# A change to a kernel

A Trainium2 kernel in raw Bass. Each change is traced through the code before it is run; then its result is given, and at the end why.

## The inputs

From the reference program:

~~~python
kernel_name = 'mk_conv_attn_hybrid_d2_conv_nchw128_r4_524494'
~~~

The reference program's inputs, by name, type and shape:

~~~text
x: float32 [8, 32, 16, 16]
L0_conv_w_off: float32 [18, 32, 3, 3]
L0_conv_b_off: float32 [18]
L0_conv_w_dcn: float32 [32, 32, 3, 3]
L1_attn_v_matrix: float32 [4, 8, 1, 32, 32]
L1_attn_q_matrix: float32 [4, 8, 1, 32, 32]
L1_ffn_gate_w: float32 [16, 32]
L1_ffn_gate_b: float32 [16]
L1_ffn_weight1: float32 [16, 33, 128]
L1_ffn_weight2: float32 [16, 129, 32]
~~~

## The kernel

This version passes the check below. Parts that the changes do not touch are left out, as marked.

~~~python
from contextlib import ExitStack
import numpy as np
import concourse.bass as bass
from concourse import mybir
F32 = mybir.dt.float32
ACT = mybir.ActivationFunctionType
ALU = mybir.AluOpType
AX = mybir.AxisListType
B, C, H, W = 8, 32, 16, 16
T = H * W
TAPS, KS = 9, 3
LAYERS, HEADS = 4, 8
E, HID, TOPK = 16, 128, 8
EPS = 1e-5
P = 128
GB = P // C
G = B // GB
PAIRS = GB // 2
BR = 4
BLOCKS = H // BR
BP = BR * W
UNITS = PAIRS * BLOCKS
WR = P // W
DENSE_ROWS = (0, WR)
LOCAL_ROWS = tuple(min(max(BR * j - 2, 0), H - WR) for j in range(BLOCKS))
NW = len(LOCAL_ROWS)
OC = 2 * TAPS
HATS = {"local": 4, "dense": 2}
RING = 3
# ... lines 30 to 54 left out
FIRST = ("identity", "pick_offsets")
def build(nc, ap):
# ... lines 57 to 59 left out
    with ExitStack() as ctx:
        def sb(name, shape):
            return ctx.enter_context(nc.sbuf_tensor(name, shape, F32))
        def sem(name):
            return ctx.enter_context(nc.semaphore(name))
        table = sb("table", [P, all_w])
        at = {}
# ... lines 67 to 70 left out
        ident = at["identity"]
        same_image3 = at["same_image"].rearrange("p (b c) -> p b c", b=GB)
# ... lines 73 to 78 left out
        v_t = sb("v_t", [P, LAYERS, 2, C])
        gate_w = sb("gate_w", [P, G, P])
        gate_c = sb("gate_c", [P, G, P])
# ... lines 82 to 98 left out
        is_far = ctx.enter_context(nc.sbuf_tensor("is_far", [1, 1], mybir.dt.int32))
        hat_y = sb("hat_y", [P, G, UNITS * TAPS * H])
        hat_x = sb("hat_x", [P, G, UNITS * TAPS * W])
        hats = sb("hats", [P, 2 * TAPS * T])
        wts = sb("wts", [P, 2, BLOCKS * TAPS * 2 * P])
        samp = sb("samp", [P, 2, 2, T])
        samp8 = sb("samp8", [P, T])
# ... lines 106 to 108 left out
        ln_r = sb("ln_r", [P, 2, G, GB])
        ln_rep = sb("ln_rep", [P, 2, E, G, GB])
        z_t = [[sb(f"z_t{n}_{g}", [P, 2, P]) for g in range(G)] for n in range(2)]
        z = [sb(f"z{g}", [P, T]) for g in range(G)]
        gram = [sb(f"gram{g}", [P, P]) for g in range(G)]
        qg = [sb(f"qg{g}", [P, HEADS * C]) for g in range(G)]
        step = [sb(f"step{g}", [P, P]) for g in range(G)]
        step_c = [sb(f"step_c{g}", [P, P]) for g in range(G)]
        ga = [sb(f"ga{g}", [P, P]) for g in range(G)]
        x2 = [sb(f"x2_{g}", [P, T]) for g in range(G)]
        raw = sb("raw", [P, T])
        logit = sb("logit", [P, T])
        logit_r = sb("logit_r", [P, T])
        top = sb("top", [P, TOPK])
        neg_max = sb("neg_max", [P, 2])
# ... lines 124 to 127 left out
        route_t = sb("route_t", [P, 2, P])
        pool_d = sb("pool_d", [P, GB, G * E])
        pool_e = sb("pool_e", [P, E, B])
        hid_d = sb("hid_d", [P, 4, 4 * 5 * B])
        ex_d = sb("ex_d", [P, B, C])
        y = [sb(f"y{g}", [P, T]) for g in range(G)]
        bank = [ctx.enter_context(nc.psum_tensor(f"bank{i}", [P, 512], F32)) for i in range(8)]
        ring = bank[:RING]
        smp_ps = [bank[3], bank[4]]
        s8_ps = bank[5]
        conv_ps = bank[6]
        tok_ps = [bank[7], bank[6]]
        ch_ps = [bank[3], bank[2]]
        chain_ps = [bank[0], bank[1]]
        raw_ps = bank[0]
        scale_ps = bank[1]
        route_ps = [bank[1], bank[5]]
        pool_ps = bank[4]
        y_ps = [bank[3], bank[2]]
        warm_ps = bank[7]
        s = {n: sem(n) for n in (
            "x0_in", "x1_in", "tab0_in", "tab1_in", "woff_in", "wk_in", "qv_in", "ffn_in",
            "warm_set", "hid_set", "eps_set", "pad_set", "gn_var", "gn_std", "pad_done", "gn_done", "off_mm", "off_done", "gnt_mm",
            "gnt_done", "offt_mm", "offt_done", "dist_x", "abs_x", "hat_x", "dist_y", "abs_y", "hat_y", "near_n",
            "near_mm", "near_done", "prod", "tr_bank", "evac", "smp_mm", "smp0_done", "smp1_done",
            "s8_done", "conv_mm", "co_mm", "x1_done",
            "gate_mm", "gate_done", "raw_mm", "raw_done", "recip_done", "scale_rep", "scale_mm", "logit_done", "top_done", "prob_done", "route_done", "rt_mm", "rt_done",
            "pl_mm", "pl_done", "sp_mm", "sp_done", "hid_mm", "hid_done", "ex_mm", "ex_done",
            "y_mm", "y_done", "y1_done", "out_done", "vector_op", "act_table")}
        for n in ("ln_mm", "ln_sq", "ln_var", "ln_std", "zt_done", "z_tr", "z_done", "gram_mm", "gram_done",
                  "qg_mm", "qg_done", "step_mm", "step_done", "comp_done", "ga_mm", "ga_done",
                  "move_mm", "move_done", "next_mm", "att_mm", "x2_done"):
            s[n] = [sem(f"{n}{g}") for g in range(G)]
        block = ctx.enter_context(nc.Block())
        def windows(mode, j):
            return (j,) if mode == "local" else (0, NW - 1)
        def hats_of(mode, u):
            size = TAPS * P * len(windows(mode, 0))
            at_u = u % HATS[mode] * size
            return hats[:, at_u:at_u + size]
        def banks(mode, n, j):
            nw = len(windows(mode, 0))
            return n * TAPS * nw * BLOCKS // 4 + -(-TAPS * nw * (j + 1) // 4)
        PN = G * PAIRS
        U = PN * BLOCKS
        @block.sync
        def _(sp):
# ... lines 175 to 181 left out
            sp.dma_start(q_t[:], ap["q_t"]).then_inc(s["qv_in"], 16)
            sp.dma_start(v_t[:], ap["v_t"]).then_inc(s["qv_in"], 16)
            sp.dma_start(gate_w[:], ap["gate_w"]).then_inc(s["ffn_in"], 16)
            sp.dma_start(gate_b[:], ap["gate_b"]).then_inc(s["ffn_in"], 16)
            sp.dma_start(w1[:], ap["w1"]).then_inc(s["ffn_in"], 16)
# ... lines 187 to 192 left out
        FFN_IN = 16 * 6
        PARTS = ((0, (0,)), (0, (1,)), (1, (0, 1)))
        def part_of(buf, k):
            g, pairs = PARTS[k]
            size = BLOCKS * TAPS * W
            return buf[:, g, pairs[0] * size:(pairs[-1] + 1) * size]
        def distance_x(eng, k):
            g, pairs = PARTS[k]
            n = len(pairs) * BLOCKS
            o = off_t[:, g, pairs[0] * BLOCKS * TAPS:(pairs[-1] + 1) * BLOCKS * TAPS, 1]
            eng.tensor_tensor(
                part_of(hat_x, k).rearrange("p (u n) -> p u n", u=n).rearrange("p u (k q) -> p u k q", k=TAPS),
                at["dx_base"].rearrange("p (k q) -> p k q", k=TAPS).unsqueeze(1).broadcast_to([P, n, TAPS, W]),
                o.rearrange("p (u k) -> p u k", k=TAPS).unsqueeze(3).broadcast_to([P, n, TAPS, W]),
                ALU.add).then_inc(s["dist_x"], 1)
        def distance_y(eng, k):
            g, pairs = PARTS[k]
            n = len(pairs)
            o = off_t[:, g, pairs[0] * BLOCKS * TAPS:(pairs[-1] + 1) * BLOCKS * TAPS, 0]
            eng.tensor_tensor(
                part_of(hat_y, k).rearrange("p (r n) -> p r n", r=n).rearrange("p r (u q) -> p r u q", q=H),
                at["dy_base"].rearrange("p (u q) -> p u q", q=H).unsqueeze(1).broadcast_to([P, n, BLOCKS * TAPS, H]),
                o.rearrange("p (r u) -> p r u", r=n).unsqueeze(3).broadcast_to([P, n, BLOCKS * TAPS, H]),
                ALU.add).then_inc(s["dist_y"], 1)
# ... lines 217 to 231 left out
        def _(dve):
            count = [0]
            def link(ins):
                count[0] += 1
                ins.then_inc(s["vector_op"], 1)
                dve.wait_ge(s["vector_op"], count[0])
            def issue(ins):
                count[0] += 1
                ins.then_inc(s["vector_op"], 1)
                return count[0]
            def group_norm(g):
                dve.wait_ge(s["x0_in"] if g == 0 else s["x1_in"], 16)
                link(dve.bn_stats(gn_stats[:, g, :], x_in[g][:]))
                r = gn_r
                dve.bn_aggr(gn_mv[:, g, :], gn_stats[:, g, :]).then_inc(s["gn_var"], 1)
                dve.wait_ge(s["gn_std"], g + 1)
                link(dve.reciprocal(r[:, g, 4:5], r[:, g, 1:2]))
                dve.wait_ge(s["pad_set"], g + 1)
                dve.tensor_scalar(gn_pad[g][:, 1:H + 1, 1:W + 1], x_in[g][:].rearrange("p (h w) -> p h w", h=H),
                                  gn_mv[:, g, 0:1], r[:, g, 4:5], ALU.subtract, ALU.mult).then_inc(s["pad_done"], 1)
            def largest(g):
                dve.wait_ge(s["off_done"], g + 1)
                link(dve.tensor_reduce(near_max[:, g:g + 1], off[g][:], AX.X, ALU.max, apply_absolute_value=True))
            def count_near():
                dve.tensor_scalar(near_max[:], near_max[:], 1.0, 0.0, ALU.is_le, ALU.add,
                                  accum_out=near_n[:]).then_inc(s["near_n"], 1)
            def decide():
                dve.wait_ge(s["near_mm"], 1)
                dve.tensor_scalar(is_far[:], bank[6][0:1, 0:1], float(G * GB * TAPS), None,
                                  ALU.is_lt).then_inc(s["near_done"], 1)
            def hat(buf, k, absd, done):
                dve.wait_ge(s[absd], k + 1)
                d = part_of(buf, k)
                dve.tensor_scalar(d, d, 1.0, 1.0, ALU.min, ALU.subtract).then_inc(s[done], 1)
            def product(mode, u):
                nr, g, v = WR if mode == "local" else H, u // UNITS, u % UNITS
                if u in (0, BLOCKS, UNITS):
                    part = (0, BLOCKS, UNITS).index(u)
                    dve.wait_ge(s["hat_x"], part + 1)
                    dve.wait_ge(s["hat_y"], part + 1)
                old = u - HATS[mode]
                if old >= 0:
                    dve.wait_ge(s["tr_bank"], banks(mode, old // BLOCKS, old % BLOCKS))
                r0 = LOCAL_ROWS[v % BLOCKS] if mode == "local" else 0
                hy = hat_y[:, g, v * TAPS * H:(v + 1) * TAPS * H].rearrange("p (k q) -> p k q", k=TAPS)[:, :, r0:r0 + nr]
                hx = hat_x[:, g, v * TAPS * W:(v + 1) * TAPS * W].rearrange("p (k q) -> p k q", k=TAPS)
                out = hats_of(mode, u).rearrange("p (k m) -> p k m", k=TAPS).rearrange("p k (r q) -> p k r q", q=W)
                for taps in ((slice(0, 4), slice(4, TAPS)) if u == 0 else (slice(0, TAPS),)):
                    n = taps.stop - taps.start
                    dve.tensor_tensor(out[:, taps], hy[:, taps].unsqueeze(3).broadcast_to([P, n, nr, W]),
                                      hx[:, taps].unsqueeze(2).broadcast_to([P, n, nr, W]),
                                      ALU.mult).then_inc(s["prod"], 1)
            def sampled(n):
                dve.wait_ge(s["smp_mm"], n + 1)
                if n >= 1:
                    dve.wait_ge(s["conv_mm"], n)
                dve.tensor_copy(samp[:, 0].rearrange("p k t -> p (k t)"), smp_ps[0][:]).then_inc(s["smp0_done"], 1)
            def x1_sum(g):
                dve.wait_ge(s["co_mm"], g + 1)
                dve.tensor_tensor(x1[g][:], conv_ps[:, 0:T], x_in[g][:], ALU.add).then_inc(s["x1_done"], 1)
            def convolve(mode):
                for u in range(U):
                    product(mode, u)
                    n, j = divmod(u, BLOCKS)
                    if j == 2 and n >= 1:
                        sampled(n - 1)
                    if u == 2:
                        hat(hat_x, 1, "abs_x", "hat_x")
                    if u == 3:
                        hat(hat_y, 1, "abs_y", "hat_y")
                    if u == BLOCKS + 1:
                        hat(hat_x, 2, "abs_x", "hat_x")
                    if u == BLOCKS + 3:
                        hat(hat_y, 2, "abs_y", "hat_y")
                    if u == UNITS + 3:
                        x1_sum(0)
                    if u == UNITS + 6:
                        ln_variance(0, 0)
                    if u == UNITS + 7:
                        ln_scale(0)
                gram_copy(0)
                sampled(PN - 1)
                x1_sum(G - 1)
            seg = lambda a: a.rearrange("p (s c) -> p s c", c=C)
            def ln_variance(n, g):
                st = lambda k: ln_s[:, n, k, g, :]
                dve.wait_ge(s["ln_sq"][g], n + 1)
                dve.tensor_reduce(st(1), seg(ln_sq[g][:]), AX.X, ALU.add).then_inc(s["ln_var"][g], 1)
            def ln_scale(g):
                st = lambda k: ln_s[:, 0, k, g, :]
                dve.wait_ge(s["ln_std"][g], 1)
                link(dve.reciprocal(st(6), st(3)))
                dve.tensor_tensor(seg(z_t[0][g][:].rearrange("p h q -> p (h q)")), seg(tok_ps[g][:, 0:T]),
                                  st(6).unsqueeze(2).broadcast_to([P, 2 * GB, C]), ALU.mult).then_inc(s["zt_done"][g], 1)
            def token_scale(g):
                dve.wait_ge(s["ln_std"][g], 2)
                dve.reciprocal(ln_r[:, :, g, :], ln_s[:, 1, 3, g, :].rearrange("p (h b) -> p h b", h=2)).then_inc(s["recip_done"], 1)
                dve.wait_ge(s["recip_done"], g + 1)
                for h in range(2):
                    dve.tensor_copy(ln_rep[:, h, :, g, :], ln_r[:, h, g, :].unsqueeze(1).broadcast_to([P, E, GB])).then_inc(s["scale_rep"], 1)
                dve.tensor_tensor(z_t[1][g][:].rearrange("p h (b c) -> p h b c", b=GB),
                                  tok_ps[g][:, 0:T].rearrange("p (h b c) -> p h b c", h=2, b=GB),
                                  ln_r[:, :, g, :].unsqueeze(3).broadcast_to([P, 2, GB, C]),
                                  ALU.mult).then_inc(s["zt_done"][g], 1)
            def gram_copy(g):
                dve.wait_ge(s["gram_mm"][g], 1)
                dve.tensor_copy(gram[g][:], tok_ps[g][:, 2 * P:3 * P]).then_inc(s["gram_done"][g], 1)
            def chain_step(l, g):
                dve.wait_ge(s["step_mm"][g], l + 1)
                dve.scalar_tensor_tensor(out=step[g][:].rearrange("p (b c) -> p b c", b=GB),
                                         in0=chain_ps[g][:, T:T + C].unsqueeze(1).broadcast_to([P, GB, C]),
                                         scalar=1.0 / (T * HEADS), in1=same_image3, op0=ALU.mult,
                                         op1=ALU.mult).then_inc(s["step_done"][g], 1)
                if l < LAYERS - 1:
                    dve.tensor_scalar(step_c[g][:].rearrange("p (b c) -> p b c", b=GB),
                                      chain_ps[g][:, T:T + C].unsqueeze(1).broadcast_to([P, GB, C]),
                                      1.0 / (T * HEADS), None, ALU.mult).then_inc(s["comp_done"][g], 1)
            def chain_gram(l, g):
                dve.wait_ge(s["ga_mm"][g], l + 1)
                dve.tensor_tensor(ga[g][:], chain_ps[g][:, T + C:T + C + P], at["same_image"],
                                  ALU.mult).then_inc(s["ga_done"][g], 1)
            def x2_sum(g):
                dve.wait_ge(s["att_mm"][g], 1)
                dve.tensor_tensor(x2[g][:], ch_ps[g][:, 0:T], x1[g][:], ALU.add).then_inc(s["x2_done"][g], 1)
            def experts():
                dve.wait_ge(s["scale_mm"], 1)
                dve.wait_ge(s["raw_done"], 1)
                dve.tensor_tensor(logit[:], scale_ps[:, 0:T], raw[:], ALU.mult).then_inc(s["logit_done"], 1)
                dve.wait_ge(s["logit_done"], 1)
                dve.max(top[:], logit[:]).then_inc(s["top_done"], 1)
                dve.wait_ge(s["top_done"], 1)
                link(dve.tensor_scalar(neg_max[:, 0:1], top[:, 0:1], gate_b[:, 0:1], -1.0, ALU.add, ALU.mult))
                dve.tensor_scalar(neg_max[:, 1:2], neg_max[:, 0:1], gate_b[:, 0:1], None, ALU.add).then_inc(s["top_done"], 1)
                link(dve.match_replace(logit_r[:], top[:], logit[:], -3.0e38))
                issue(dve.tensor_tensor(chosen[:], logit[:], logit_r[:], ALU.not_equal))
                dve.wait_ge(s["prob_done"], 1)
                link(dve.reciprocal(prob_s[:, 1:2], prob_s[:, 0:1]))
                for h in range(2):
                    q = slice(h * P, (h + 1) * P)
                    dve.scalar_tensor_tensor(out=route[:, q], in0=prob[:, q], scalar=prob_s[:, 1:2], in1=chosen[:, q],
                                             op0=ALU.mult, op1=ALU.mult).then_inc(s["route_done"], 1)
                dve.wait_ge(s["pl_mm"], 1)
                dve.tensor_tensor(pool_d[:], pool_ps[:, 0:G * E].unsqueeze(1).broadcast_to([P, GB, G * E]), same_image3,
                                  ALU.mult).then_inc(s["pl_done"], 1)
                dve.wait_ge(s["sp_mm"], 1)
                dve.tensor_tensor(pool_e[:].rearrange("p e (g b) -> p g e b", g=G),
                                  bank[5][:, 0:P].rearrange("p (b g e) -> p g e b", b=GB, g=G),
                                  at["quarter_expert"].unsqueeze(1).unsqueeze(3).broadcast_to([P, G, E, GB]),
                                  ALU.mult).then_inc(s["sp_done"], 1)
                dve.wait_ge(s["ex_mm"], 1)
                for g in range(G):
                    b = slice(g * GB, (g + 1) * GB)
                    dve.tensor_tensor(ex_d[:, b], bank[7][:, 0:C].unsqueeze(1).broadcast_to([P, GB, C]),
                                      at["own_image"][:, b].unsqueeze(2).broadcast_to([P, GB, C]),
                                      ALU.mult).then_inc(s["ex_done"], 1)
                dve.wait_ge(s["y_mm"], 1)
                dve.tensor_copy(y[0][:], y_ps[0][:, 0:T]).then_inc(s["y_done"], 1)
# ... lines 389 to 405 left out
            with dve.If(far_flag):
                convolve("dense")
            count[0] = links
            with dve.Else():
                convolve("local")
            chain_step(0, 0)
            ln_variance(0, 1)
            chain_gram(0, 0)
            ln_scale(1)
            gram_copy(1)
            for l in range(1, LAYERS):
                chain_step(l, 0)
                if l < LAYERS - 1:
                    chain_gram(l, 0)
                chain_step(l - 1, 1)
                chain_gram(l - 1, 1)
            x2_sum(0)
            ln_variance(1, 0)
            chain_step(LAYERS - 1, 1)
            token_scale(0)
            x2_sum(1)
            ln_variance(1, 1)
            token_scale(1)
# ... lines 429 to 431 left out
        def _(act):
# ... lines 433 to 435 left out
            def group_norm(g):
                act.wait_ge(s["gn_var"], g + 1)
                act.activation(gn_r[:, g, 1:2], gn_mv[:, g, 1:2], ACT.Sqrt, bias=eps[:, 0:1]).then_inc(s["gn_std"], 1)
            def contiguous(g):
                act.wait_ge(s["pad_done"], g + 1)
                act.copy(gn[g][:].rearrange("p (h w) -> p h w", h=H),
                         gn_pad[g][:, 1:H + 1, 1:W + 1]).then_inc(s["gn_done"], 1)
            def offsets(g):
                act.wait_ge(s["off_mm"], g + 1)
                if g == 0:
                    act.wait_ge(s["woff_in"], 32)
                act.activation(off[g][:], bank[g][0:GB * OC, 0:T], ACT.Identity,
                               bias=b_off[0:GB * OC, 0:1]).then_inc(s["off_done"], 1)
            def windows_t(g):
                act.wait_ge(s["gnt_mm"], g + 1)
                act.copy(gn_t[g][:].rearrange("p w q -> p (w q)"), bank[2 + g][:]).then_inc(s["gnt_done"], 1)
            def magnitude(buf, k, dist, absd):
                act.wait_ge(s[dist], k + 1)
                d = part_of(buf, k)
                act.activation(d, d, ACT.Abs).then_inc(s[absd], 1)
            def sampled(n):
                act.wait_ge(s["smp_mm"], n + 1)
                if n >= 1:
                    act.wait_ge(s["conv_mm"], n)
                act.copy(samp[:, 1].rearrange("p k t -> p (k t)"), smp_ps[1][:]).then_inc(s["smp1_done"], 1)
                g, pr = divmod(n, PAIRS)
                if pr == PAIRS - 1:
                    if g:
                        act.wait_ge(s["co_mm"], g)
                    act.copy(samp8[:], s8_ps[:, 0:T]).then_inc(s["s8_done"], 1)
            def convolve(mode):
                nw = len(windows(mode, 0))
                per = TAPS * BLOCKS * nw // 4
                for n in range(PN):
                    if n >= 2:
                        act.wait_ge(s["smp_mm"], n - 1)
                    for i in range(per):
                        if n >= 1 and i == 2 * TAPS * nw // 4:
                            sampled(n - 1)
                        if n == PN - 1 and i == TAPS * nw // 4:
                            ln_square(0, 0)
                        if n == PN - 1 and i == 3 * TAPS * nw // 4:
                            ln_root(0, 0)
                        if n == 0 and i == 3 * TAPS * nw // 4:
                            magnitude(hat_x, 2, "dist_x", "abs_x")
                        if n == 1 and i == 2 * TAPS * nw // 4:
                            magnitude(hat_y, 2, "dist_y", "abs_y")
                        f = n * per + i
                        act.wait_ge(s["tr_bank"], f + 1)
                        act.copy(wts[:, n % 2, 512 * i:512 * i + 512], ring[f % RING][:]).then_inc(s["evac"], 1)
                sampled(PN - 1)
            def ln_square(n, g):
                act.wait_ge(s["ln_mm"][g], n + 1)
                act.activation(ln_sq[g][:], tok_ps[g][:, 0:T], ACT.Square).then_inc(s["ln_sq"][g], 1)
            def ln_root(n, g):
                act.wait_ge(s["ln_var"][g], n + 1)
                act.activation(ln_s[:, n, 3, g, :], ln_s[:, n, 1, g, :], ACT.Sqrt, bias=eps[:, 0:1],
                               scale=1.0 / C).then_inc(s["ln_std"][g], 1)
            def z_copy(g):
                act.wait_ge(s["z_tr"][g], 1)
                act.copy(z[g][:], ch_ps[g][:, 0:T]).then_inc(s["z_done"][g], 1)
            def chain_heads(l, g):
                act.wait_ge(s["qg_mm"][g], l + 1)
                act.copy(qg[g][:], chain_ps[g][:, 0:T]).then_inc(s["qg_done"][g], 1)
            def chain_next(l, g):
                act.wait_ge(s["next_mm"][g], l + 1)
                act.copy(gram[g][:], chain_ps[g][:, T + C:T + C + P]).then_inc(s["gram_done"][g], 1)
            def chain_move(l, g):
                act.wait_ge(s["move_mm"][g], l + 1)
                act.copy(z[g][:], ch_ps[g][:, 0:T]).then_inc(s["move_done"][g], 1)
            def gate_center():
                act.wait_ge(s["gate_mm"], 1)
                act.copy(gate_c[:].rearrange("p g n -> p (g n)"), bank[4][:, 0:G * P]).then_inc(s["gate_done"], 1)
            for g in range(G):
                group_norm(g)
            for g in range(G):
                contiguous(g)
            offsets(0)
            magnitude(hat_x, 0, "dist_x", "abs_x")
# ... lines 515 to 520 left out
            act.wait_ge(s["offt_mm"], 2)
            act.copy(off_t[:, 1].rearrange("p u a -> p (u a)"), bank[5][:, 0:UNITS * OC]).then_inc(s["offt_done"], 1)
            act.wait_ge(s["near_done"], 1)
            far_flag = act.value_load(is_far[0:1, 0:1], min_val=0, max_val=1)
            with act.If(far_flag):
                convolve("dense")
            with act.Else():
                convolve("local")
            chain_heads(0, 0)
            z_copy(0)
            ln_square(0, 1)
            ln_root(0, 1)
            chain_next(0, 0)
            chain_move(0, 0)
            chain_heads(1, 0)
            chain_heads(0, 1)
            z_copy(1)
            gate_center()
            for l in range(1, LAYERS):
                if l < LAYERS - 1:
                    chain_next(l, 0)
                chain_next(l - 1, 1)
                if l < LAYERS - 1:
                    chain_move(l, 0)
                    chain_heads(l + 1, 0)
                chain_move(l - 1, 1)
                chain_heads(l, 1)
            ln_square(1, 0)
            ln_root(1, 0)
            ln_square(1, 1)
            act.wait_ge(s["raw_mm"], 1)
            act.copy(raw[:], raw_ps[:, 0:T]).then_inc(s["raw_done"], 1)
            ln_root(1, 1)
            act.wait_ge(s["act_table"], 1)
# ... lines 555 to 560 left out
            for h in range(2):
                act.wait_ge(s["rt_mm"], h + 1)
                act.copy(route_t[:, h, :], route_ps[h][:, 0:P]).then_inc(s["rt_done"], 1)
            act.wait_ge(s["hid_mm"], 1)
            act.wait_ge(s["hid_set"], 1)
            act.activation(hid_d[:].rearrange("p q (e n) -> p q e n", e=4)[:, :, :, 0:B],
                           bank[6][:, 0:P].rearrange("p (q e n) -> p q e n", q=4, e=4), ACT.Gelu).then_inc(s["hid_done"], 1)
            act.wait_ge(s["y_mm"], 2)
            act.copy(y[1][:], y_ps[1][:, 0:T]).then_inc(s["y1_done"], 1)
            act.wait_ge(s["y1_done"], 1)
            act.dma_start(ap["out"][1], y[1][:]).then_inc(s["out_done"], 16)
        @block.tensor
        def _(pe):
            def keep_busy(n):
                pe.wait_ge(s["warm_set"], 1)
                for _ in range(n):
                    pe.matmul(warm_ps[:, 0:T], warm[:, 0:P], warm[:], start=True, stop=True)
            def fill(n, out):
                for _ in range(n):
                    pe.matmul(out[:, 0:P], warm[:, 0:P], warm[:, 0:P], start=True, stop=True)
            def offsets(g, taps):
                pe.wait_ge(s["pad_done"], g + 1)
                if g == 0:
                    pe.wait_ge(s["woff_in"], 32)
                for t in taps:
                    dy, dx = divmod(t, KS)
                    mm = pe.matmul(bank[g][0:GB * OC, 0:T], w_off[:, t, :], gn_pad[g][:, dy:dy + H, dx:dx + W],
                                   start=(t == 0), stop=(t == TAPS - 1))
                if t == TAPS - 1:
                    mm.then_inc(s["off_mm"], 1)
            def windows_t(g):
                pe.wait_ge(s["gn_done"], g + 1)
                for w, r in enumerate(LOCAL_ROWS):
                    mm = pe.transpose(bank[2 + g][:, w * P:(w + 1) * P], gn[g][:, r * W:(r + WR) * W], ident)
                mm.then_inc(s["gnt_mm"], 1)
            def offsets_t(g):
                pe.wait_ge(s["off_done"], g + 1)
                if g == 0:
                    pe.wait_ge(s["tab0_in"], 16)
                out = bank[4 + g][:, 0:UNITS * OC].rearrange("p (r j c) -> p r j c", r=PAIRS, j=BLOCKS)
                pick = at["pick_offsets"][0:GB * OC].rearrange("p (r i c) -> p r i c", r=PAIRS, i=2)
                for j in range(BLOCKS):
                    for i in range(2):
                        mm = pe.matmul(out[i * BP:(i + 1) * BP, :, j, :], off[g][:, j * BP:(j + 1) * BP],
                                       pick[:, :, i, :], start=True, stop=True)
                mm.then_inc(s["offt_mm"], 1)
            def count_near():
                pe.wait_ge(s["tab1_in"], 16)
                pe.wait_ge(s["near_n"], 1)
                pe.matmul(bank[6][0:1, 0:1], near_n[:], at["row_channels"][0:GB * OC, :], start=True,
                          stop=True).then_inc(s["near_mm"], 1)
            def transposes(mode, u, half):
                n, j = divmod(u, BLOCKS)
                nw = len(windows(mode, 0))
                per = TAPS * BLOCKS * nw // 4
                pe.wait_ge(s["prod"], half + 1 if u == 0 else u + 2)
                for i in (range(4 * nw), range(4 * nw, TAPS * nw))[half]:
                    slot = j * TAPS * nw + i
                    f = n * per + slot // 4
                    if slot % 4 == 0 and f >= RING:
                        pe.wait_ge(s["evac"], f - RING + 1)
                    mm = pe.transpose(ring[f % RING][:, (slot % 4) * P:(slot % 4 + 1) * P],
                                      hats_of(mode, u)[:, i * P:(i + 1) * P], ident)
                    if slot % 4 == 3:
                        mm.then_inc(s["tr_bank"], 1)
            def sample(mode, u, i):
                n, j = divmod(u, BLOCKS)
                g, pr = divmod(n, PAIRS)
                nw = len(windows(mode, 0))
                if j == 0 and n:
                    pe.wait_ge(s[f"smp{i}_done"], n)
                if j == 0 and pr == 0 and g:
                    pe.wait_ge(s["s8_done"], g)
                pe.wait_ge(s["evac"], banks(mode, n, j))
                w = wts[:, n % 2, 0:BLOCKS * TAPS * nw * P].rearrange("q (j k m) -> q j k m", j=BLOCKS, k=TAPS)
                w = w.rearrange("q j k (h i p) -> q j k h i p", h=nw, i=2)
                b = 2 * pr + i
                for h, win in enumerate(windows(mode, j)):
                    lhs = gn_t[g][:, win, b * C:(b + 1) * C]
                    for jj in range(4):
                        pe.matmul(
                            smp_ps[i][jj * C:(jj + 1) * C, :].rearrange("p (k t) -> p k t", k=2)[:, :, j * BP:(j + 1) * BP],
                            lhs, w[:, j, jj:TAPS - 1:4, h, i, :], start=(h == 0), stop=(h == nw - 1),
                            tile_position=(0, jj * C))
                    mm = pe.matmul(s8_ps[b * C:(b + 1) * C, j * BP:(j + 1) * BP], lhs, w[:, j, TAPS - 1, h, i, :],
                                   start=(h == 0), stop=(h == nw - 1), tile_position=(0, b * C))
                if j == BLOCKS - 1 and i == 1:
                    mm.then_inc(s["smp_mm"], 1)
            def contract(n):
# ... lines 650 to 662 left out
                if pr == PAIRS - 1:
                    pe.wait_ge(s["s8_done"], g + 1)
                    pe.matmul(conv_ps[:, 0:T], w_k8[:], samp8[:], start=False, stop=True,
                              skip_group_check=True).then_inc(s["co_mm"], 1)
            def convolve(mode):
                pe.wait_ge(s["gnt_done"], G)
                for u in range(U):
                    transposes(mode, u, 0)
                    transposes(mode, u, 1)
                    if u > BLOCKS and u % BLOCKS == 2:
                        contract(u // BLOCKS - 1)
                    if u >= 2:
                        sample(mode, u - 2, 0)
                        sample(mode, u - 2, 1)
                    if u == UNITS + 3:
                        center(0, 0)
                for u in range(U - 2, U):
                    for i in range(2):
                        sample(mode, u, i)
                    if u == U - 2:
                        gram_start(0)
                pe.wait_ge(s["qv_in"], 32)
                chain_heads(0, 0)
                contract(PN - 1)
            def center(n, g):
                src = (x1, x2)[n]
                if n == 0:
                    pe.wait_ge(s["x1_done"], g + 1)
                else:
                    pe.wait_ge(s["x2_done"][g], 1)
                for h in range(2):
                    mm = pe.matmul(tok_ps[g][:, h * P:(h + 1) * P], src[g][:, h * P:(h + 1) * P], at["center"],
                                   start=True, stop=True)
                mm.then_inc(s["ln_mm"][g], 1)
            def gram_start(g):
                pe.wait_ge(s["zt_done"][g], 1)
                for b in range(GB):
                    q = slice(b * C, (b + 1) * C)
                    for h in range(2):
                        for r in range(4):
                            mm = pe.matmul(tok_ps[g][r * C:(r + 1) * C, 2 * P + b * C:2 * P + (b + 1) * C], z_t[0][g][:, h, q],
                                           z_t[0][g][:, h, q], start=(h == 0), stop=(h == 1), tile_position=(0, r * C),
                                           skip_group_check=True)
                mm.then_inc(s["gram_mm"][g], 1)
            def z_back(g):
                pe.wait_ge(s["zt_done"][g], 1)
                for h in range(2):
                    mm = pe.transpose(ch_ps[g][:, h * P:(h + 1) * P], z_t[0][g][:, h, :], ident)
                mm.then_inc(s["z_tr"][g], 1)
            def chain_heads(l, g):
                pe.wait_ge(s["gram_done"][g], l + 1)
                for b in range(GB):
                    for r in range(4):
                        rows = slice(r * C, (r + 1) * C)
                        mm = pe.matmul(chain_ps[g][rows, b * 2 * C:(b + 1) * 2 * C], gram[g][rows, b * C:(b + 1) * C],
                                       q_t[rows, l, :], start=True, stop=True, tile_position=(r * C, r * C),
                                       skip_group_check=True)
                mm.then_inc(s["qg_mm"][g], 1)
            def chain_part(l, g):
                pe.wait_ge(s["qg_done"][g], l + 1)
                pe.matmul(chain_ps[g][:, T:T + C], ident, at["step_identity"], start=True, stop=False, skip_group_check=True)
                for half in range(2):
                    for b in range(GB):
                        at_b = b * 2 * C + half * C
                        mm = pe.matmul(chain_ps[g][b * C:(b + 1) * C, T:T + C], qg[g][:, at_b:at_b + C], v_t[:, l, half, :],
                                       start=False, stop=(half == 1), tile_position=(0, b * C), skip_group_check=True)
                mm.then_inc(s["step_mm"][g], 1)
            def chain_gram(l, g):
                pe.wait_ge(s["step_done"][g], l + 1)
                if l < LAYERS - 1:
                    pe.wait_ge(s["comp_done"][g], l + 1)
                pe.matmul(chain_ps[g][:, T + C:T + C + P], gram[g][:], step[g][:], start=True,
                          stop=True).then_inc(s["ga_mm"][g], 1)
            def chain_next(l, g):
                pe.wait_ge(s["ga_done"][g], l + 1)
                pe.matmul(chain_ps[g][:, T + C:T + C + P], step_c[g][:], ga[g][:],
                          start=True, stop=True).then_inc(s["next_mm"][g], 1)
            def chain_move(l, g):
                pe.wait_ge(s["step_done"][g], l + 1)
                if l:
                    pe.wait_ge(s["move_done"][g], l)
                else:
                    pe.wait_ge(s["z_done"][g], 1)
                pe.matmul(ch_ps[g][:, 0:T], step[g][:], z[g][:], start=True, stop=True).then_inc(s["move_mm"][g], 1)
            def attend(g):
                pe.wait_ge(s["step_done"][g], LAYERS)
                pe.wait_ge(s["move_done"][g], LAYERS - 1)
                pe.matmul(ch_ps[g][:, 0:T], step[g][:], z[g][:], start=True, stop=True).then_inc(s["att_mm"][g], 1)
            def gate_center():
                pe.wait_ge(s["ffn_in"], FFN_IN)
                for g in range(G):
                    mm = pe.matmul(bank[4][:, g * P:(g + 1) * P], at["center"], gate_w[:, g, :], start=True, stop=True)
                mm.then_inc(s["gate_mm"], 1)
            def gate(g):
                if g == 0:
                    pe.wait_ge(s["gate_done"], 1)
                mm = pe.matmul(raw_ps[:, 0:T], gate_c[:, g, :], x2[g][:], start=(g == 0), stop=(g == G - 1))
                if g == G - 1:
                    mm.then_inc(s["raw_mm"], 1)
            def experts():
                pe.wait_ge(s["scale_rep"], 2 * G)
                for h in range(2):
                    mm = pe.transpose(scale_ps[:, h * P:(h + 1) * P], ln_rep[:, h].rearrange("p e g b -> p (e g b)"), ident)
                mm.then_inc(s["scale_mm"], 1)
                for g in range(G):
                    pe.matmul(y_ps[g][:, 0:T], ident, x2[g][:], start=True, stop=False, skip_group_check=True)
                fill(8, bank[4])
                for h in range(2):
                    pe.wait_ge(s["route_done"], h + 1)
                    pe.transpose(route_ps[h][:, 0:P], route[:, h * P:(h + 1) * P], ident).then_inc(s["rt_mm"], 1)
                pe.matmul(bank[6][:, 0:P], b1[:], at["expert_columns"][0:E, :], start=True, stop=False,
                          skip_group_check=True)
                pe.wait_ge(s["rt_done"], 2)
# ... lines 776 to 803 left out
                for g in range(G):
                    pe.wait_ge(s["ex_done"], g + 1)
                    pe.matmul(y_ps[g][:, 0:T], ex_d[:, g * GB:(g + 1) * GB, :].rearrange("p b o -> p (b o)"), route[:],
                              start=False, stop=True, skip_group_check=True).then_inc(s["y_mm"], 1)
            keep_busy(5)
            offsets(0, range(TAPS))
# ... lines 810 to 820 left out
                convolve("dense")
            with pe.Else():
                convolve("local")
            z_back(0)
            chain_part(0, 0)
            center(0, 1)
            chain_gram(0, 0)
            chain_move(0, 0)
            chain_next(0, 0)
            gram_start(1)
            chain_heads(1, 0)
            chain_heads(0, 1)
            z_back(1)
            chain_part(1, 0)
            gate_center()
            for l in range(1, LAYERS):
                if l < LAYERS - 1:
                    chain_gram(l, 0)
                chain_part(l - 1, 1)
                if l < LAYERS - 1:
                    chain_next(l, 0)
                    chain_move(l, 0)
                else:
                    attend(0)
                chain_gram(l - 1, 1)
                if l < LAYERS - 1:
                    chain_heads(l + 1, 0)
                chain_move(l - 1, 1)
                chain_next(l - 1, 1)
                if l < LAYERS - 1:
                    chain_part(l + 1, 0)
                chain_heads(l, 1)
            center(1, 0)
            chain_part(LAYERS - 1, 1)
            gate(0)
            attend(1)
            center(1, 1)
            gate(1)
            experts()
def kernel(x, L0_conv_w_off, L0_conv_b_off, L0_conv_w_dcn, L1_attn_v_matrix, L1_attn_q_matrix,
           L1_ffn_gate_w, L1_ffn_gate_b, L1_ffn_weight1, L1_ffn_weight2):
# ... lines 862 to 874 left out
    a["b_off"][:GB * OC, 0] = np.tile(np.asarray(L0_conv_b_off), GB)
# ... lines 876 to 897 left out
    ap = {n: nc.dram_tensor("in_" + n, v.shape, F32, kind="ExternalInput").ap() for n, v in a.items()}
    ap["out"] = nc.dram_tensor("out", (G, P, T), F32, kind="ExternalOutput").ap()
# ... lines 900 to 903 left out
~~~

## The check

Each version is built for the chip and then run in the instruction-level simulator with its race detector on. The run must end, and the outputs must be finite and agree with the reference within bounds. A version can fail by a data race, a semaphore race, a deadlock, NaN or inf, wrong values, a read of memory that it has not written, or a refusal by the build. The simulator fills memory that was never written with NaN and refuses most reads of bytes that still belong to an earlier tile. The race detector takes semaphore waits and drains, with what follows from them, as order. Queue order serves between TensorE's matmuls and transposes, except in the row-tile case below; on another engine it does not order a compute instruction's write after an earlier compute instruction's read, whatever the distance. It also counts as data races, when nothing orders them, two engines on one PSUM bank and 32-partition quadrant, reads included; two matmuls from different row tiles of one tiling mode into one bank and quadrant; and two Pool instructions in which different Q7 cores both read or both write the same 16 partitions, the cores being counted from each operand's start partition. A wait on an engine's compute instruction covers its earlier compute instructions. Most reads of SBUF or PSUM bytes last written under another tensor's name are refused, padding included.

## Change 1, to the kernel above

~~~diff
--- before.py
+++ after.py
@@ -112,9 +112,8 @@
         z = [sb(f"z{g}", [P, T]) for g in range(G)]
         gram = [sb(f"gram{g}", [P, P]) for g in range(G)]
         qg = [sb(f"qg{g}", [P, HEADS * C]) for g in range(G)]
-        step = [sb(f"step{g}", [P, P]) for g in range(G)]
-        step_c = [sb(f"step_c{g}", [P, P]) for g in range(G)]
-        ga = [sb(f"ga{g}", [P, P]) for g in range(G)]
+        step = [sb(f"step{g}", [P, C]) for g in range(G)]
+        ga = [sb(f"ga{g}", [P, C]) for g in range(G)]
         x2 = [sb(f"x2_{g}", [P, T]) for g in range(G)]
         raw = sb("raw", [P, T])
         logit = sb("logit", [P, T])
@@ -131,14 +130,16 @@
         hid_d = sb("hid_d", [P, 4, 4 * 5 * B])
         ex_d = sb("ex_d", [P, B, C])
         y = [sb(f"y{g}", [P, T]) for g in range(G)]
-        bank = [ctx.enter_context(nc.psum_tensor(f"bank{i}", [P, 512], F32)) for i in range(8)]
+        banks = ctx.enter_context(nc.psum_tensor("banks", [P, 8, 512], F32))
+        bank = [banks[:, i] for i in (3, 7, 2, 1, 4, 5, 6, 0)]
         ring = bank[:RING]
         smp_ps = [bank[3], bank[4]]
         s8_ps = bank[5]
         conv_ps = bank[6]
-        tok_ps = [bank[7], bank[6]]
+        tok_ps = [bank[7], bank[7]]
         ch_ps = [bank[3], bank[2]]
         chain_ps = [bank[0], bank[1]]
+        next_ps = [banks[:, 3 + g:7 + g, 512 - C:512] for g in range(G)]
         raw_ps = bank[0]
         scale_ps = bank[1]
         route_ps = [bank[1], bank[5]]
@@ -155,7 +156,7 @@
             "pl_mm", "pl_done", "sp_mm", "sp_done", "hid_mm", "hid_done", "ex_mm", "ex_done",
             "y_mm", "y_done", "y1_done", "out_done", "vector_op", "act_table")}
         for n in ("ln_mm", "ln_sq", "ln_var", "ln_std", "zt_done", "z_tr", "z_done", "gram_mm", "gram_done",
-                  "qg_mm", "qg_done", "step_mm", "step_done", "comp_done", "ga_mm", "ga_done",
+                  "qg_mm", "qg_done", "step_mm", "step_done", "ga_mm", "ga_done",
                   "move_mm", "move_done", "next_mm", "att_mm", "x2_done"):
             s[n] = [sem(f"{n}{g}") for g in range(G)]
         block = ctx.enter_context(nc.Block())
@@ -165,7 +166,7 @@
             size = TAPS * P * len(windows(mode, 0))
             at_u = u % HATS[mode] * size
             return hats[:, at_u:at_u + size]
-        def banks(mode, n, j):
+        def filled(mode, n, j):
             nw = len(windows(mode, 0))
             return n * TAPS * nw * BLOCKS // 4 + -(-TAPS * nw * (j + 1) // 4)
         PN = G * PAIRS
@@ -271,7 +272,7 @@
                     dve.wait_ge(s["hat_y"], part + 1)
                 old = u - HATS[mode]
                 if old >= 0:
-                    dve.wait_ge(s["tr_bank"], banks(mode, old // BLOCKS, old % BLOCKS))
+                    dve.wait_ge(s["tr_bank"], filled(mode, old // BLOCKS, old % BLOCKS))
                 r0 = LOCAL_ROWS[v % BLOCKS] if mode == "local" else 0
                 hy = hat_y[:, g, v * TAPS * H:(v + 1) * TAPS * H].rearrange("p (k q) -> p k q", k=TAPS)[:, :, r0:r0 + nr]
                 hx = hat_x[:, g, v * TAPS * W:(v + 1) * TAPS * W].rearrange("p (k q) -> p k q", k=TAPS)
@@ -338,18 +339,11 @@
                 dve.tensor_copy(gram[g][:], tok_ps[g][:, 2 * P:3 * P]).then_inc(s["gram_done"][g], 1)
             def chain_step(l, g):
                 dve.wait_ge(s["step_mm"][g], l + 1)
-                dve.scalar_tensor_tensor(out=step[g][:].rearrange("p (b c) -> p b c", b=GB),
-                                         in0=chain_ps[g][:, T:T + C].unsqueeze(1).broadcast_to([P, GB, C]),
-                                         scalar=1.0 / (T * HEADS), in1=same_image3, op0=ALU.mult,
-                                         op1=ALU.mult).then_inc(s["step_done"][g], 1)
-                if l < LAYERS - 1:
-                    dve.tensor_scalar(step_c[g][:].rearrange("p (b c) -> p b c", b=GB),
-                                      chain_ps[g][:, T:T + C].unsqueeze(1).broadcast_to([P, GB, C]),
-                                      1.0 / (T * HEADS), None, ALU.mult).then_inc(s["comp_done"][g], 1)
+                dve.tensor_scalar(step[g][:], chain_ps[g][:, T:T + C], 1.0 / (T * HEADS), None,
+                                  ALU.mult).then_inc(s["step_done"][g], 1)
             def chain_gram(l, g):
                 dve.wait_ge(s["ga_mm"][g], l + 1)
-                dve.tensor_tensor(ga[g][:], chain_ps[g][:, T + C:T + C + P], at["same_image"],
-                                  ALU.mult).then_inc(s["ga_done"][g], 1)
+                dve.tensor_copy(ga[g][:], chain_ps[g][:, T + C:T + 2 * C]).then_inc(s["ga_done"][g], 1)
             def x2_sum(g):
                 dve.wait_ge(s["att_mm"][g], 1)
                 dve.tensor_tensor(x2[g][:], ch_ps[g][:, 0:T], x1[g][:], ALU.add).then_inc(s["x2_done"][g], 1)
@@ -409,17 +403,20 @@
             with dve.Else():
                 convolve("local")
             chain_step(0, 0)
+            chain_gram(0, 0)
             ln_variance(0, 1)
-            chain_gram(0, 0)
             ln_scale(1)
             gram_copy(1)
+            chain_step(1, 0)
             for l in range(1, LAYERS):
-                chain_step(l, 0)
                 if l < LAYERS - 1:
                     chain_gram(l, 0)
+                if l == LAYERS - 1:
+                    x2_sum(0)
                 chain_step(l - 1, 1)
                 chain_gram(l - 1, 1)
-            x2_sum(0)
+                if l < LAYERS - 1:
+                    chain_step(l + 1, 0)
             ln_variance(1, 0)
             chain_step(LAYERS - 1, 1)
             token_scale(0)
@@ -499,13 +496,13 @@
                 act.copy(qg[g][:], chain_ps[g][:, 0:T]).then_inc(s["qg_done"][g], 1)
             def chain_next(l, g):
                 act.wait_ge(s["next_mm"][g], l + 1)
-                act.copy(gram[g][:], chain_ps[g][:, T + C:T + C + P]).then_inc(s["gram_done"][g], 1)
+                act.copy(gram[g][:].rearrange("p (b c) -> p b c", b=GB), next_ps[g]).then_inc(s["gram_done"][g], 1)
             def chain_move(l, g):
                 act.wait_ge(s["move_mm"][g], l + 1)
                 act.copy(z[g][:], ch_ps[g][:, 0:T]).then_inc(s["move_done"][g], 1)
             def gate_center():
                 act.wait_ge(s["gate_mm"], 1)
-                act.copy(gate_c[:].rearrange("p g n -> p (g n)"), bank[4][:, 0:G * P]).then_inc(s["gate_done"], 1)
+                act.copy(gate_c[:].rearrange("p g n -> p (g n)"), tok_ps[0][:, 0:G * P]).then_inc(s["gate_done"], 1)
             for g in range(G):
                 group_norm(g)
             for g in range(G):
@@ -529,23 +526,24 @@
             chain_heads(0, 0)
             z_copy(0)
             ln_square(0, 1)
+            chain_move(0, 0)
             ln_root(0, 1)
             chain_next(0, 0)
-            chain_move(0, 0)
             chain_heads(1, 0)
+            z_copy(1)
             chain_heads(0, 1)
-            z_copy(1)
             gate_center()
             for l in range(1, LAYERS):
                 if l < LAYERS - 1:
+                    chain_move(l, 0)
                     chain_next(l, 0)
+                chain_move(l - 1, 1)
+                if l < LAYERS - 1:
+                    chain_heads(l + 1, 0)
                 chain_next(l - 1, 1)
-                if l < LAYERS - 1:
-                    chain_move(l, 0)
-                    chain_heads(l + 1, 0)
-                chain_move(l - 1, 1)
+                if l == LAYERS - 1:
+                    ln_square(1, 0)
                 chain_heads(l, 1)
-            ln_square(1, 0)
             ln_root(1, 0)
             ln_square(1, 1)
             act.wait_ge(s["raw_mm"], 1)
@@ -631,7 +629,7 @@
                     pe.wait_ge(s[f"smp{i}_done"], n)
                 if j == 0 and pr == 0 and g:
                     pe.wait_ge(s["s8_done"], g)
-                pe.wait_ge(s["evac"], banks(mode, n, j))
+                pe.wait_ge(s["evac"], filled(mode, n, j))
                 w = wts[:, n % 2, 0:BLOCKS * TAPS * nw * P].rearrange("q (j k m) -> q j k m", j=BLOCKS, k=TAPS)
                 w = w.rearrange("q j k (h i p) -> q j k h i p", h=nw, i=2)
                 b = 2 * pr + i
@@ -690,6 +688,10 @@
                     pe.wait_ge(s["x1_done"], g + 1)
                 else:
                     pe.wait_ge(s["x2_done"][g], 1)
+                    if g:
+                        pe.wait_ge(s["zt_done"][0], 2)
+                    else:
+                        pe.wait_ge(s["gate_done"], 1)
                 for h in range(2):
                     mm = pe.matmul(tok_ps[g][:, h * P:(h + 1) * P], src[g][:, h * P:(h + 1) * P], at["center"],
                                    start=True, stop=True)
@@ -720,7 +722,10 @@
                 mm.then_inc(s["qg_mm"][g], 1)
             def chain_part(l, g):
                 pe.wait_ge(s["qg_done"][g], l + 1)
-                pe.matmul(chain_ps[g][:, T:T + C], ident, at["step_identity"], start=True, stop=False, skip_group_check=True)
+                for b in range(GB):
+                    rows = slice(b * C, (b + 1) * C)
+                    pe.matmul(chain_ps[g][rows, T:T + C], ident[rows, rows], at["step_identity"][rows, :], start=True, stop=False,
+                              tile_position=(b * C, b * C), skip_group_check=True)
                 for half in range(2):
                     for b in range(GB):
                         at_b = b * 2 * C + half * C
@@ -729,29 +734,40 @@
                 mm.then_inc(s["step_mm"][g], 1)
             def chain_gram(l, g):
                 pe.wait_ge(s["step_done"][g], l + 1)
-                if l < LAYERS - 1:
-                    pe.wait_ge(s["comp_done"][g], l + 1)
-                pe.matmul(chain_ps[g][:, T + C:T + C + P], gram[g][:], step[g][:], start=True,
-                          stop=True).then_inc(s["ga_mm"][g], 1)
+                for b in range(GB):
+                    rows = slice(b * C, (b + 1) * C)
+                    mm = pe.matmul(chain_ps[g][rows, T + C:T + 2 * C], gram[g][rows, rows], step[g][rows, :], start=True, stop=True,
+                                   tile_position=(b * C, b * C), skip_group_check=True)
+                mm.then_inc(s["ga_mm"][g], 1)
             def chain_next(l, g):
                 pe.wait_ge(s["ga_done"][g], l + 1)
-                pe.matmul(chain_ps[g][:, T + C:T + C + P], step_c[g][:], ga[g][:],
-                          start=True, stop=True).then_inc(s["next_mm"][g], 1)
+                for r in range(4):
+                    for b in range(GB):
+                        rows = slice(b * C, (b + 1) * C)
+                        mm = pe.matmul(next_ps[g][r * C:(r + 1) * C, b], step[g][rows, :], ga[g][rows, :], start=True,
+                                       stop=True, tile_position=(b * C, r * C), skip_group_check=True)
+                mm.then_inc(s["next_mm"][g], 1)
+            def move(g):
+                for b in range(GB):
+                    rows = slice(b * C, (b + 1) * C)
+                    mm = pe.matmul(ch_ps[g][rows, 0:T], step[g][rows, :], z[g][rows, :], start=True, stop=True,
+                                   tile_position=(b * C, b * C), skip_group_check=True)
+                return mm
             def chain_move(l, g):
                 pe.wait_ge(s["step_done"][g], l + 1)
                 if l:
                     pe.wait_ge(s["move_done"][g], l)
                 else:
                     pe.wait_ge(s["z_done"][g], 1)
-                pe.matmul(ch_ps[g][:, 0:T], step[g][:], z[g][:], start=True, stop=True).then_inc(s["move_mm"][g], 1)
+                move(g).then_inc(s["move_mm"][g], 1)
             def attend(g):
                 pe.wait_ge(s["step_done"][g], LAYERS)
                 pe.wait_ge(s["move_done"][g], LAYERS - 1)
-                pe.matmul(ch_ps[g][:, 0:T], step[g][:], z[g][:], start=True, stop=True).then_inc(s["att_mm"][g], 1)
+                move(g).then_inc(s["att_mm"][g], 1)
             def gate_center():
                 pe.wait_ge(s["ffn_in"], FFN_IN)
                 for g in range(G):
-                    mm = pe.matmul(bank[4][:, g * P:(g + 1) * P], at["center"], gate_w[:, g, :], start=True, stop=True)
+                    mm = pe.matmul(tok_ps[0][:, g * P:(g + 1) * P], at["center"], gate_w[:, g, :], start=True, stop=True)
                 mm.then_inc(s["gate_mm"], 1)
             def gate(g):
                 if g == 0:
@@ -824,35 +840,36 @@
             z_back(0)
             chain_part(0, 0)
             center(0, 1)
+            chain_move(0, 0)
             chain_gram(0, 0)
-            chain_move(0, 0)
             chain_next(0, 0)
+            chain_heads(1, 0)
             gram_start(1)
-            chain_heads(1, 0)
-            chain_heads(0, 1)
             z_back(1)
             chain_part(1, 0)
+            chain_heads(0, 1)
             gate_center()
             for l in range(1, LAYERS):
                 if l < LAYERS - 1:
+                    chain_move(l, 0)
                     chain_gram(l, 0)
+                else:
+                    attend(0)
                 chain_part(l - 1, 1)
                 if l < LAYERS - 1:
                     chain_next(l, 0)
-                    chain_move(l, 0)
-                else:
-                    attend(0)
+                chain_move(l - 1, 1)
                 chain_gram(l - 1, 1)
                 if l < LAYERS - 1:
                     chain_heads(l + 1, 0)
-                chain_move(l - 1, 1)
                 chain_next(l - 1, 1)
                 if l < LAYERS - 1:
                     chain_part(l + 1, 0)
+                else:
+                    center(1, 0)
                 chain_heads(l, 1)
-            center(1, 0)
+            gate(0)
             chain_part(LAYERS - 1, 1)
-            gate(0)
             attend(1)
             center(1, 1)
             gate(1)
~~~

### Trace

1. Hunks in order.
   - `step` and `ga` shrink to `[P, C]`; `step_c` goes.
   - PSUM becomes one tensor `banks`. `bank[0..7]` are physical 3, 7, 2, 1, 4, 5, 6, 0. Both `tok_ps` are physical 0. `next_ps[g]` is physical 3+g to 6+g, columns 480 to 511.
   - `comp_done` goes; the function `banks` becomes `filled`, at its definition and both printed calls.
   - DVE `chain_step` and `chain_gram` become plain `[P, 32]` moves, and the DVE order changes.
   - ACT `chain_next` reads four banks, `gate_center` reads `tok_ps[0]`, and the ACT order changes.
   - PE: `center(1, g)` gains waits; the chain matmuls become 32-row tiles; the order changes.

2. Is the algebra the same? `gram_start` leaves G_b in column block b, repeated in all four row groups. Old `chain_gram`, masked, gave G_b^T S_b on the diagonal. The new one uses `gram[g][rows, rows]` and `step[g][rows, :]`, giving that block in rows b. Old `chain_next` gave S_b^T(G_b S_b) in every row group r, column block b. The new one writes `next_ps[g][r * C:(r + 1) * C, b]` from `step[g][rows, :]` and `ga[g][rows, :]`, which is the same. The move was block diagonal, and `move` computes each block. In `chain_part` the `ident` blocks copy `step_identity` rows to the same rows. Values agree.

3. Shapes and initialisation. `next_ps[g]` is [128, 4, 32] and the `gram` view matches. Loops r=0..3, b=0..3 write all 128 partitions of all four blocks, so ACT reads nothing unwritten. A matmul output is [32, 32] within one bank; ACT may read several banks. Each 32-row operand starts at b*32 and each output at r*32 or b*32, matching `tile_position`.

4. Does `start=True` clear a live group? In `chain_part` the ident matmul b clears only quadrant b of the chain bank. The half matmuls then use `start=False`, and nothing starts in that bank meanwhile. `next_ps` on physical 4, 5, 6 could clear sample or conv groups, but those have ended: `center(0, 1)` waits `x1_done` at 2, which follows `co_mm`. The raw group opened by `gate(0)` is in physical 3; until `gate(1)` PE writes only physical 7, 2 and 0. It stays intact.

5. Row tiles inside one `chain_next`: row tile b goes only to bank 3+g+b, so no two row tiles share a bank. Against `chain_gram`, which put row tile 1 in quadrant 1 of physical 3, `chain_next(l, 0)` puts row tile 0 there. The former increments `ga_mm`, DVE waits on it and increments `ga_done`, and PE waits for that. `chain_heads(l+1, 0)` returns to row tile r after `gram_done`. In `chain_part` ident row tile b is followed by 128-row matmuls of another mode.

6. Row tiles between the groups. Physical 4 gets row tile 1 from g=0 and row tile 0 from g=1. For l=1, PE issues `chain_next(1, 0)`, later `chain_gram(0, 1)`, then `chain_next(0, 1)`, which waits `ga_done[1]` at 1. DVE raised that after `ga_mm[1]`, whose wait covers the earlier `chain_next(1, 0)`. Backwards, `chain_next(2, 0)` waits `ga_done[0]` at 3, behind `chain_gram(2, 0)`, issued after `chain_next(0, 1)`. Ordered both ways.

7. ACT reads of `next_ps` against the other group's PE writes. `chain_heads(2, 0)` waits `gram_done[0]` at 3, raised by ACT's `chain_next(1, 0)` copy, and precedes PE `chain_next(0, 1)`. For the reverse, `chain_heads(1, 1)` waits `gram_done[1]` at 2 before `chain_next(2, 0)`. At l=3 the previous g=0 read was covered by `chain_heads(3, 0)` at l=2, and `chain_heads(3, 1)` covers the last g=1 read before the tail.

8. First use of physical 4, 5, 6 against the convolution's readers. ACT copies `smp_ps[1]` and then `s8_ps`; the printed `contract` tail waits `s8_done` before `co_mm`; DVE `x1_sum(1)` reads conv and raises `x1_done` to 2; PE `center(0, 1)` waits. All precede `chain_next(0, 0)`. Other lines of `contract` are left out, but this chain does not need them.

9. The shared token bank, physical 0. `center(0, 1)` follows `chain_heads(0, 0)`, whose `gram_done[0]` wait covers `gram_copy(0)` and `ln_scale(0)`; `ln_square(0, 0)` is ordered through `ln_sq`. For g=1, `zt_done[1]` and `gram_done[1]` precede `gate_center`, because `chain_heads(0, 1)` stands before it. `center(1, 0)` waits `gate_done`. `center(1, 1)` waits `zt_done[0]` at 2, raised after both `token_scale(0)` reads, and `ln_square(1, 0)` comes earlier through `ln_var`. Closed.

10. SBUF reuse. `chain_step(1, 0)` overwrites `step[0]` after `step_mm[0]` at 2; `chain_part(1, 0)` is issued after `chain_move(0, 0)` and `chain_next(0, 0)`, so their reads are covered. For g=1, `chain_part(l, 1)` comes one loop after `chain_next(l-1, 1)`. `ga` is rewritten after `ga_mm`, behind the previous `chain_next`. `gram` is rewritten after `next_mm`, behind its heads and gram reads. The removed `comp_done` was raised by the `step_c` instruction, which also read `chain_ps` and is gone with that read; `step_done` now covers the sole buffer and the sole read.

11. Deadlock, prologue. PE: move(0,0), gram(0,0), next(0,0), heads(1,0), gram_start(1), z_back(1), part(1,0), heads(0,1). Heads(1,0) needs ACT next(0,0), behind `ln_root(0, 1)`, which needs DVE `ln_variance(0, 1)`; that needs `ln_square(0, 1)`, fed by the earlier `center(0, 1)`. DVE has already done gram(0,0). ACT `z_copy(1)` meets `z_tr[1]` after `ln_scale(1)`. No cycle.

12. Loop l=1. PE: move(1,0), gram(1,0), part(0,1), next(1,0), move(0,1), gram(0,1), heads(2,0), next(0,1), part(2,0), heads(1,1). ACT: move, next, move, heads, next, heads in the same group order. DVE: gram(1,0), step(0,1), gram(0,1), step(2,0). Each wait has its producer earlier; l=2 repeats this.

13. Loop l=3 and tail. `attend(0)` needs `step_done[0]` 4 (step(3,0) ended l=2) and `move_done[0]` 3. DVE `x2_sum(0)` precedes step(2,1); `center(1, 0)` follows `chain_next(2, 1)`, ACT squares, then heads(3,1). `gate(0)` on physical 3 follows `x2_done[0]`, behind `chain_step(3, 0)`. `center(1, 1)` needs `token_scale(0)`, which precedes `x2_sum(1)` and needs `ln_root(1, 0)`, already issued. It finishes.

14. Tail banks: `scale_ps` is physical 7, last read by `chain_step(3, 1)`, covered by `scale_rep`. Expert use of `bank[7]` follows `route_done`, after `token_scale(1)`. Part of `experts` is left out.

15. The riskiest new access is `next_ps` overlapping on physical 4 to 6 between groups; `pe.wait_ge(s["gram_done"][g], l + 1)` in `chain_heads` closes its reads, and the `ga_mm`/`ga_done` pair its row tiles. No fault was found, so the forecast is that the check passes.

Verdict before the run: it passes the check (chance of passing: 90 in 100).

### Result

The version passed the check. It also gave the right result on a Trainium2 chip.

## Why change 1 passed

A near version failed with a data race:

~~~text
PsumBankConflict: PSUM bank conflict (core 0): PE WRITE(banks03) and the earlier PE WRITE(banks03) both use PSUM bank 3, partitions 0-31, and nothing orders them: the earlier instruction is PE instruction #442 and engine PE is only synchronized with PE instructions through #441. PSUM collision: two Tensor Engine matmuls from different row tiles (stationary operands at SBUF partitions 0 and 96, tiling mode 32x32) write the same PSUM bank quadrant (partitions 0-31 and 0-31) without ordering. The PE array runs different row tiles of one tiling mode concurrently; on trn2 this is NRT error 1004 (PSUM_COLLISION) at 4 or more fp32 columns per matmul and silently wrong sums at 1-2 columns.
[cut]
~~~

From that version to this one (the hunks that bear on the fault; 8 others are left out):

~~~diff
--- before.py
+++ after.py
@@ -131,16 +131,14 @@
         ex_d = sb("ex_d", [P, B, C])
         y = [sb(f"y{g}", [P, T]) for g in range(G)]
-        banks03 = ctx.enter_context(nc.psum_tensor("banks03", [P, 4, 512], F32))
-        bank = [banks03[:, i] for i in range(4)]
-        bank += [ctx.enter_context(nc.psum_tensor(f"bank{i}", [P, 512], F32)) for i in range(4, 8)]
+        banks = ctx.enter_context(nc.psum_tensor("banks", [P, 8, 512], F32))
+        bank = [banks[:, i] for i in (3, 7, 2, 1, 4, 5, 6, 0)]
         ring = bank[:RING]
         smp_ps = [bank[3], bank[4]]
         s8_ps = bank[5]
         conv_ps = bank[6]
-        tok_ps = [bank[7], bank[6]]
+        tok_ps = [bank[7], bank[7]]
         ch_ps = [bank[3], bank[2]]
         chain_ps = [bank[0], bank[1]]
-        step_ps = [bank[4], bank[5]]
-        next_ps = [banks03[:, :, 512 - (2 - g) * C:512 - (1 - g) * C] for g in range(G)]
+        next_ps = [banks[:, 3 + g:7 + g, 512 - C:512] for g in range(G)]
         raw_ps = bank[0]
         scale_ps = bank[1]
@@ -839,6 +841,6 @@
             chain_part(0, 0)
             center(0, 1)
+            chain_move(0, 0)
             chain_gram(0, 0)
-            chain_move(0, 0)
             chain_next(0, 0)
             chain_heads(1, 0)
@@ -850,6 +852,6 @@
             for l in range(1, LAYERS):
                 if l < LAYERS - 1:
+                    chain_move(l, 0)
                     chain_gram(l, 0)
-                    chain_move(l, 0)
                 else:
                     attend(0)
@@ -857,6 +859,6 @@
                 if l < LAYERS - 1:
                     chain_next(l, 0)
+                chain_move(l - 1, 1)
                 chain_gram(l - 1, 1)
-                chain_move(l - 1, 1)
                 if l < LAYERS - 1:
                     chain_heads(l + 1, 0)
~~~

In the near version `next_ps` covered `banks03` banks 0 to 3. `ch_ps = [bank[3], bank[2]]` placed the move output in bank 3, where `chain_next` also wrote block b=3 from row tile 96. PE ran `chain_gram`, `chain_move`, `chain_next`. The wait on `ga_done` covers PE only up to `chain_gram`, since its last matmul raises `ga_mm`, so the move stays outside it. The message fits: PE is synchronised through #441, likely the last `chain_gram` matmul, and #442 is likely the move's b=0 matmul, row tile 0, against row tile 96 of `chain_next`, both in partitions 0-31.

Two edits prevent this. `bank = [banks[:, i] for i in (3, 7, 2, 1, 4, 5, 6, 0)]` puts `ch_ps` in physical 1 and 2, while `next_ps` spans 3 to 6 and 4 to 7, so they share no bank. The new order also issues `chain_move` before `chain_gram`, so the same wait covers it. Whether either edit alone suffices is not run.

`next_ps[0]` still shares physical 3 with `chain_ps[0]`, and `next_ps[1]` shares 7 with `chain_ps[1]`. There the `ga_mm`/`ga_done` pair orders gram before next, and `gram_done` orders next before heads. The rule, row tiles of one tiling mode in one bank and quadrant, is stated by the message and by the Trainium skill's PSUM page.

The trace in hindsight. The forecast was right. Steps 5 to 7 decided it: the `ga_mm`/`ga_done` pair, the order between groups on physical 4, and the `gram_done` waits. The trace never compared `ch_ps` with `next_ps`, the pair the near version broke. Step 1 gives the bank map and step 4 counts physical 2 among the tail writes, but no step draws that `ch_ps` lies in physical 1 and 2, outside `next_ps`. Step 9 says "both `token_scale(0)` reads"; `token_scale` reads `tok_ps` once, in its final `tensor_tensor`, and its two copies read `ln_r`. Steps 8 and 14 touch the left-out parts of `contract` and `experts`; the pass settles those for the simulator, and the given chip run returned the right result.

To carry over. When small row-tiled matmuls spread one output over several PSUM banks, list every other row-tiled output in those banks and quadrants, and check that the wait before the second write covers the last matmul of the first, not only one issued earlier.
